# Spacing the Pool engine's indirect record stores with small memsets counted on a semaphore

A Trainium2 kernel in raw Bass, reviewed for correctness before it was run.

## The reference

~~~python
import numpy as np
import jax
import jax.numpy as jnp
def _softmax(x, axis=-1):
    return jax.nn.softmax(x, axis=axis)
def _gelu(x):
    return jax.nn.gelu(x, approximate=True)
def _silu(x):
    return jax.nn.silu(x)
def _sigmoid(x):
    return jax.nn.sigmoid(x)
def _layernorm(x, axis=-1, eps=1e-05):
    m = jnp.mean(x, axis=axis, keepdims=True)
    v = jnp.var(x, axis=axis, keepdims=True)
    return (x - m) / jnp.sqrt(v + eps)
def _scatter_add(tgt, idx, src, axis=0):
    return tgt.at[idx].add(src)
def _segment_sum(src, seg, n):
    return jax.ops.segment_sum(src, seg, n)
kernel_name = 'mk_gnn_resnorm_d4_gnn_r32_e615af'
def setup_inputs(seed: int=0):
    np.random.seed(seed)
    _w = jnp.asarray
    def _rec_inputs():
        import jax
        import jax.numpy as jnp
        _gk = jax.random.key(seed)
        x = -0.000202 + 1 * jax.random.normal(jax.random.fold_in(_gk, 1), (3125, 64), jnp.float32)
        _s = jax.random.randint(jax.random.fold_in(_gk, 2), (25000,), 0, 3125, jnp.int32)
        _d = jax.random.randint(jax.random.fold_in(_gk, 3), (25000,), 0, 3125, jnp.int32)
        _loop = jnp.arange(3125, dtype=jnp.int32)
        src = jnp.concatenate([_s, _d, _loop])
        dst = jnp.concatenate([_d, _s, _loop])
        _o = jnp.argsort(dst, stable=True)
        src = src[_o]
        dst = dst[_o]
        edge_attr_32 = 0.000196303 + 1.00016 * jax.random.normal(jax.random.fold_in(_gk, 12), (53125, 32), jnp.float32)
        edge_type_3 = jax.random.randint(jax.random.fold_in(_gk, 14), (53125,), 0, 3, jnp.int32)
        edge_weight = jax.random.uniform(jax.random.fold_in(_gk, 15), (53125,), jnp.float32, 0.0, 0.999998)
        return (x, src, dst, edge_attr_32, edge_type_3, edge_weight)
    x, src, dst, edge_attr_32, edge_type_3, edge_weight = _rec_inputs()
    def _L0_gnn_setup():
        import jax, jax.numpy as jnp
        import numpy as np
        N_NODES = 3125
        N_EDGES = 50000
        C = 64
        L = 3
        BN_EPS = 1e-05
        def _bn(h, g, b):
            return g * (h * (1.0 / np.sqrt(1.0 + BN_EPS))) + b
        key = jax.random.key(seed)
        ks = jax.random.split(key, 16)
        x = jax.random.normal(ks[0], (N_NODES, C), dtype=jnp.float32)
        edge_index = jax.random.randint(ks[1], (2, N_EDGES), 0, N_NODES, dtype=jnp.int32)
        s = 1.0 / np.sqrt(C)
        W1 = jax.random.normal(ks[2], (L, C, C), dtype=jnp.float32) * s
        b1 = jnp.zeros((L, C), dtype=jnp.float32)
        g1 = jnp.ones((L, C), dtype=jnp.float32)
        be1 = jnp.zeros((L, C), dtype=jnp.float32)
        W2 = jax.random.normal(ks[3], (L, C, C), dtype=jnp.float32) * s
        b2 = jnp.zeros((L, C), dtype=jnp.float32)
        g2 = jnp.ones((L, C), dtype=jnp.float32)
        be2 = jnp.zeros((L, C), dtype=jnp.float32)
        bn_g = jnp.ones((L, C), dtype=jnp.float32)
        bn_be = jnp.zeros((L, C), dtype=jnp.float32)
        eps = jnp.zeros((L,), dtype=jnp.float32)
        return {'x': x, 'edge_index': edge_index, 'eps': eps, 'W1': W1, 'b1': b1, 'g1': g1, 'be1': be1, 'W2': W2, 'b2': b2, 'g2': g2, 'be2': be2, 'bn_g': bn_g, 'bn_be': bn_be}
    _L0_gnn_all = _L0_gnn_setup()
    _L0_gnn_in = {k: v for k, v in _L0_gnn_all.items() if k in ('eps', 'W1', 'b1', 'g1', 'be1', 'W2', 'b2', 'g2', 'be2', 'bn_g', 'bn_be')}
    del _L0_gnn_all
    def _L1_gnn_setup():
        import jax, jax.numpy as jnp
        import numpy as np
        N_NODES = 50000
        N_EDGES = 25000
        F_X = 64
        F_E = 32
        H = 128
        F_OUT = 64
        def scatter_mean(vals, idx, num_segments):
            s = jax.ops.segment_sum(vals, idx, num_segments=num_segments)
            cnt = jax.ops.segment_sum(jnp.ones((vals.shape[0],), dtype=vals.dtype), idx, num_segments=num_segments)
            return s / jnp.maximum(cnt, 1.0)[:, None]
        key = jax.random.key(seed)
        ks = jax.random.split(key, 12)
        x = jax.random.normal(ks[0], (N_NODES, F_X), dtype=jnp.float32)
        edge_index = jax.random.randint(ks[1], (2, N_EDGES), 0, N_NODES)
        edge_attr = jax.random.normal(ks[2], (N_EDGES, F_E), dtype=jnp.float32)
        def lin(k, fan_in, fan_out):
            kw, kb = jax.random.split(k)
            bound = 1.0 / np.sqrt(fan_in)
            W = jax.random.uniform(kw, (fan_in, fan_out), minval=-bound, maxval=bound, dtype=jnp.float32)
            b = jax.random.uniform(kb, (fan_out,), minval=-bound, maxval=bound, dtype=jnp.float32)
            return (W, b)
        W1, b1 = lin(ks[3], F_X + F_E, H)
        W2, b2 = lin(ks[4], H, F_OUT)
        W3, b3 = lin(ks[5], F_X + F_OUT, H)
        W4, b4 = lin(ks[6], H, F_OUT)
        return {'x': x, 'edge_index': edge_index, 'edge_attr': edge_attr, 'W1': W1, 'b1': b1, 'W2': W2, 'b2': b2, 'W3': W3, 'b3': b3, 'W4': W4, 'b4': b4}
    _L1_gnn_all = _L1_gnn_setup()
    _L1_gnn_in = {k: v for k, v in _L1_gnn_all.items() if k in ('W1', 'b1', 'W2', 'b2', 'W3', 'b3', 'W4', 'b4')}
    del _L1_gnn_all
    def _L2_gnn_setup():
        import jax, jax.numpy as jnp
        import numpy as np
        N, E, D_IN, HEAD, HD = (3125, 50000, 64, 4, 16)
        REL = 64
        NEG_SLOPE = 0.01
        key = jax.random.key(seed)
        ks = jax.random.split(key, 8)
        init = lambda k, shape, fan: jax.random.normal(k, shape, jnp.float32) / np.sqrt(fan)
        return {'x': jax.random.normal(ks[0], (N, D_IN), jnp.float32), 'src': jax.random.randint(ks[1], (E,), 0, N), 'dst': jax.random.randint(ks[2], (E,), 0, N), 'Wl': init(ks[3], (D_IN, HEAD * HD), D_IN), 'bl': jnp.zeros((HEAD * HD,), jnp.float32), 'Wa': init(ks[4], (2 * HD, 1), 2 * HD), 'ba': jnp.zeros((1,), jnp.float32), 'Wd': init(ks[5], (D_IN, REL), D_IN), 'bd': jnp.zeros((REL,), jnp.float32), 'Wf': init(ks[6], (3 * REL, 1), 3 * REL), 'bf': jnp.zeros((1,), jnp.float32)}
    _L2_gnn_all = _L2_gnn_setup()
    _L2_gnn_in = {k: v for k, v in _L2_gnn_all.items() if k in ('Wl', 'bl', 'Wa', 'ba', 'Wd', 'bd', 'Wf', 'bf')}
    del _L2_gnn_all
    def _L3_gnn_setup():
        import jax, jax.numpy as jnp
        import numpy as np
        N_NODES = 50000
        N_EDGES = 25000
        D = 64
        N_REL = 3
        BN_EPS = 1e-05
        key = jax.random.key(seed)
        ks = jax.random.split(key, 6)
        h = jax.random.normal(ks[0], (N_NODES, D), dtype=jnp.float32)
        src = jax.random.randint(ks[1], (N_EDGES,), 0, N_NODES, dtype=jnp.int32)
        dst = jax.random.randint(ks[2], (N_EDGES,), 0, N_NODES, dtype=jnp.int32)
        rel_type = jax.random.randint(ks[3], (N_EDGES,), 0, N_REL, dtype=jnp.int32)
        norm = jax.random.uniform(ks[4], (N_EDGES,), dtype=jnp.float32)
        weight = jax.random.normal(ks[5], (N_REL, D, D), dtype=jnp.float32) * (2.0 / D) ** 0.5
        gamma = jnp.ones((D,), dtype=jnp.float32)
        beta = jnp.zeros((D,), dtype=jnp.float32)
        return {'h': h, 'src': src, 'dst': dst, 'rel_type': rel_type, 'norm': norm, 'weight': weight, 'gamma': gamma, 'beta': beta}
    _L3_gnn_all = _L3_gnn_setup()
    _L3_gnn_in = {k: v for k, v in _L3_gnn_all.items() if k in ('weight', 'gamma', 'beta')}
    del _L3_gnn_all
    return {'x': x, 'src': src, 'dst': dst, 'edge_attr_32': edge_attr_32, 'edge_type_3': edge_type_3, 'edge_weight': edge_weight, 'L0_gnn_eps': _L0_gnn_in['eps'], 'L0_gnn_W1': _L0_gnn_in['W1'], 'L0_gnn_b1': _L0_gnn_in['b1'], 'L0_gnn_g1': _L0_gnn_in['g1'], 'L0_gnn_be1': _L0_gnn_in['be1'], 'L0_gnn_W2': _L0_gnn_in['W2'], 'L0_gnn_b2': _L0_gnn_in['b2'], 'L0_gnn_g2': _L0_gnn_in['g2'], 'L0_gnn_be2': _L0_gnn_in['be2'], 'L0_gnn_bn_g': _L0_gnn_in['bn_g'], 'L0_gnn_bn_be': _L0_gnn_in['bn_be'], 'L1_gnn_W1': _L1_gnn_in['W1'], 'L1_gnn_b1': _L1_gnn_in['b1'], 'L1_gnn_W2': _L1_gnn_in['W2'], 'L1_gnn_b2': _L1_gnn_in['b2'], 'L1_gnn_W3': _L1_gnn_in['W3'], 'L1_gnn_b3': _L1_gnn_in['b3'], 'L1_gnn_W4': _L1_gnn_in['W4'], 'L1_gnn_b4': _L1_gnn_in['b4'], 'L2_gnn_Wl': _L2_gnn_in['Wl'], 'L2_gnn_bl': _L2_gnn_in['bl'], 'L2_gnn_Wa': _L2_gnn_in['Wa'], 'L2_gnn_ba': _L2_gnn_in['ba'], 'L2_gnn_Wd': _L2_gnn_in['Wd'], 'L2_gnn_bd': _L2_gnn_in['bd'], 'L2_gnn_Wf': _L2_gnn_in['Wf'], 'L2_gnn_bf': _L2_gnn_in['bf'], 'L3_gnn_weight': _L3_gnn_in['weight'], 'L3_gnn_gamma': _L3_gnn_in['gamma'], 'L3_gnn_beta': _L3_gnn_in['beta']}
def reference(x, src, dst, edge_attr_32, edge_type_3, edge_weight, L0_gnn_eps, L0_gnn_W1, L0_gnn_b1, L0_gnn_g1, L0_gnn_be1, L0_gnn_W2, L0_gnn_b2, L0_gnn_g2, L0_gnn_be2, L0_gnn_bn_g, L0_gnn_bn_be, L1_gnn_W1, L1_gnn_b1, L1_gnn_W2, L1_gnn_b2, L1_gnn_W3, L1_gnn_b3, L1_gnn_W4, L1_gnn_b4, L2_gnn_Wl, L2_gnn_bl, L2_gnn_Wa, L2_gnn_ba, L2_gnn_Wd, L2_gnn_bd, L2_gnn_Wf, L2_gnn_bf, L3_gnn_weight, L3_gnn_gamma, L3_gnn_beta):
    import jax
    import jax.numpy as jnp
    def _L0_gnn_ref(x, edge_index, eps, W1, b1, g1, be1, W2, b2, g2, be2, bn_g, bn_be):
        import jax, jax.numpy as jnp
        import numpy as np
        N_NODES = 3125
        N_EDGES = 50000
        C = 64
        L = 3
        BN_EPS = 1e-05
        def _bn(h, g, b):
            return g * (h * (1.0 / np.sqrt(1.0 + BN_EPS))) + b
        src, dst = (edge_index[0], edge_index[1])
        for i in range(L):
            agg = jax.ops.segment_sum(x[src], dst, num_segments=N_NODES)
            h = (1.0 + eps[i]) * x + agg
            h = jax.nn.relu(_bn(h @ W1[i] + b1[i], g1[i], be1[i]))
            h = jax.nn.relu(_bn(h @ W2[i] + b2[i], g2[i], be2[i]))
            x = _bn(h, bn_g[i], bn_be[i])
            if i < L - 1:
                x = jax.nn.relu(x)
        return x
    def _L1_gnn_ref(x, edge_index, edge_attr, W1, b1, W2, b2, W3, b3, W4, b4):
        import jax, jax.numpy as jnp
        import numpy as np
        N_NODES = 50000
        N_EDGES = 25000
        F_X = 64
        F_E = 32
        H = 128
        F_OUT = 64
        def scatter_mean(vals, idx, num_segments):
            s = jax.ops.segment_sum(vals, idx, num_segments=num_segments)
            cnt = jax.ops.segment_sum(jnp.ones((vals.shape[0],), dtype=vals.dtype), idx, num_segments=num_segments)
            return s / jnp.maximum(cnt, 1.0)[:, None]
        row, col = (edge_index[0], edge_index[1])
        h = jnp.concatenate([x[row], edge_attr], axis=1)
        h = jax.nn.relu(h @ W1 + b1)
        h = h @ W2 + b2
        agg = scatter_mean(h, col, x.shape[0])
        g = jnp.concatenate([x, agg], axis=1)
        g = jax.nn.relu(g @ W3 + b3)
        return g @ W4 + b4
    def _L2_gnn_ref(x, src, dst, Wl, bl, Wa, ba, Wd, bd, Wf, bf):
        import jax, jax.numpy as jnp
        import numpy as np
        N, E, D_IN, HEAD, HD = (3125, 50000, 64, 4, 16)
        REL = 64
        NEG_SLOPE = 0.01
        hx = x @ Wd + bd
        hs, hd_ = (hx[src], hx[dst])
        e = jnp.tanh(jnp.concatenate([hs, hd_, hs - hd_], axis=-1) @ Wf + bf)
        sign = jnp.sign(e)
        h = (x @ Wl + bl).reshape(N, HEAD, HD)
        sf = sign[:, :, None] * h[src]
        z = jnp.concatenate([sf, h[dst]], axis=-1)
        alpha = jax.nn.leaky_relu(jnp.squeeze(z @ Wa + ba, -1), NEG_SLOPE)
        amax = jax.ops.segment_max(alpha, dst, num_segments=N)
        amax = jnp.where(jnp.isfinite(amax), amax, 0.0)
        aexp = jnp.exp(alpha - amax[dst])
        denom = jax.ops.segment_sum(aexp, dst, num_segments=N)
        num = jax.ops.segment_sum(aexp[:, :, None] * sf, dst, num_segments=N)
        out = num / jnp.maximum(denom, 1e-16)[:, :, None]
        return out.reshape(N, HEAD * HD)
    def _L3_gnn_ref(h, src, dst, rel_type, norm, weight, gamma, beta):
        import jax, jax.numpy as jnp
        import numpy as np
        N_NODES = 50000
        N_EDGES = 25000
        D = 64
        N_REL = 3
        BN_EPS = 1e-05
        proj = jnp.einsum('nd,rdo->rno', h, weight)
        msg = proj[rel_type, src] * norm[:, None]
        Swh = jax.ops.segment_sum(msg, dst, num_segments=h.shape[0])
        mean = jnp.mean(h, axis=0)
        var = jnp.mean((h - mean) ** 2, axis=0)
        h_bn = (h - mean) * jax.lax.rsqrt(var + BN_EPS) * gamma + beta
        return jax.nn.relu(h_bn + Swh)
    edge_index = jnp.stack([src, dst])
    x = _layernorm(x + _L0_gnn_ref(x, edge_index, L0_gnn_eps, L0_gnn_W1, L0_gnn_b1, L0_gnn_g1, L0_gnn_be1, L0_gnn_W2, L0_gnn_b2, L0_gnn_g2, L0_gnn_be2, L0_gnn_bn_g, L0_gnn_bn_be), axis=-1)
    x = _layernorm(x + _L1_gnn_ref(x, edge_index, edge_attr_32, L1_gnn_W1, L1_gnn_b1, L1_gnn_W2, L1_gnn_b2, L1_gnn_W3, L1_gnn_b3, L1_gnn_W4, L1_gnn_b4), axis=-1)
    x = _layernorm(x + _L2_gnn_ref(x, src, dst, L2_gnn_Wl, L2_gnn_bl, L2_gnn_Wa, L2_gnn_ba, L2_gnn_Wd, L2_gnn_bd, L2_gnn_Wf, L2_gnn_bf), axis=-1)
    x = _layernorm(x + _L3_gnn_ref(x, src, dst, edge_type_3, edge_weight, L3_gnn_weight, L3_gnn_gamma, L3_gnn_beta), axis=-1)
    return x
_drawn_inputs = setup_inputs
def setup_inputs(seed=0):
    import zlib
    import numpy as np
    out = dict(_drawn_inputs(seed))
    spreads = {'L0_gnn_eps': (0.0, 0.597),
     'L0_gnn_b1': (0.0, 0.1),
     'L0_gnn_g1': (1.0, 0.2),
     'L0_gnn_be1': (0.0, 0.1),
     'L0_gnn_b2': (0.0, 0.1),
     'L0_gnn_g2': (1.0, 0.2),
     'L0_gnn_be2': (0.0, 0.1),
     'L0_gnn_bn_g': (1.0, 0.2),
     'L0_gnn_bn_be': (0.0, 0.1),
     'L2_gnn_bl': (0.0, 0.1),
     'L2_gnn_bd': (0.0, 0.1),
     'L3_gnn_gamma': (1.0, 0.2),
     'L3_gnn_beta': (0.0, 0.539)}
    factors = {'edge_attr_32': 3.594, 'L1_gnn_b1': 6.529, 'L1_gnn_b2': 3.251, 'L2_gnn_Wa': 4.845}
    for name, (base, spread) in spreads.items():
        noise = np.random.default_rng([zlib.crc32(name.encode()), seed]).standard_normal(out[name].shape)
        drawn = base * np.exp(spread * noise) if base else spread * noise
        out[name] = jnp.asarray(drawn.astype(out[name].dtype))
    for name, factor in factors.items():
        out[name] = (out[name] * factor).astype(out[name].dtype)
    return out
~~~

## The kernel before

This version passed the check below.

Parts that the change does not touch are left out, as marked.

~~~python
import math
from contextlib import ExitStack, contextmanager
import concourse.bass as bass
from concourse import mybir
from concourse.alu_op_type import AluOpType as ALU
F32 = mybir.dt.float32
I32 = mybir.dt.int32
BF16 = mybir.dt.bfloat16
F16 = mybir.dt.float16
U16 = mybir.dt.uint16
ACT = mybir.ActivationFunctionType
AX = mybir.AxisListType.X
N = 3125
C = 64
E_EDGES = 53125
FE = 32
HID = 128
HEADS, HD = 4, 16
RELS = 3
TILE = 128
WIN = 32
NP_, NT = 125, 25
BANK = 512
STEP = BANK - WIN
NB = -(-N // STEP)
HALF = 8
BODY = 2 * HALF
T_GIVEN = -(-E_EDGES // (TILE * BODY)) * BODY
BLOCKS = -(-N // WIN)
T_SORTED = -(-(T_GIVEN + BLOCKS) // BODY) * BODY
CH = 4
NCH = -(-NT // CH)
ROW2 = C + 2 * HEADS + 2
FAR = 1 << 20
BIG = 1.0e30
NEG_SLOPE = 0.01
BN_C = 1.0 / (1.0 + 1e-05) ** 0.5
N_LOADS = 20
N_CONSTS = 11
ARENA = 35200
NA = 9
NH = 8
SLOTS = 128
SB = NT + 1
BLOCK_ROWS = SLOTS * SB
REC = 4 + FE
QUARTER = T_GIVEN // 4
CHUNK = 13
RANKED = (QUARTER, T_GIVEN - QUARTER)
MAGIC = 12582912.0
PIECES = 3
YP = PIECES * C + 4
# ... lines 53 to 103 left out
def build(nc, I, out):
    def dram(name, shape, dt=F32):
        return nc.dram_tensor(name, shape, dt, kind="Internal").ap()
# ... lines 107 to 123 left out
    with ExitStack() as ctx:
        def sb(name, shape, dt=F32):
            return ctx.enter_context(nc.sbuf_tensor(name, shape, dt))
        TM = T_SORTED
# ... lines 128 to 156 left out
        stat = sb("stat", [NP_, 4, NT])
        bnst = sb("bnst", [C, 8])
        bn_sum = sb("bn_sum", [C, NCH])
        ps = ctx.enter_context(nc.psum_tensor("ps", [128, 8 * BANK], F32))
# ... lines 161 to 243 left out
        UW = C + HEADS + 1
# ... lines 245 to 264 left out
        NK = SB * HEADS
        ROW = C + HEADS
# ... lines 267 to 345 left out
        START = ("rank_in", "padded", "params", "consts", "dve", "ranked", "counted", "flag", "filed0", "filed1")
        sems = {name: ctx.enter_context(nc.semaphore(name)) for name in START}
        by_branch = []
        branch_sems = {}
        def sem(name):
            if name in sems:
                return sems[name]
            if name not in branch_sems:
                if len(branch_sems) == len(by_branch):
                    by_branch.append(ctx.enter_context(nc.semaphore(f"branch{len(by_branch)}")))
# ... lines 356 to 364 left out
        PARTS = ((0, 16), (16, NT))
# ... lines 366 to 370 left out
        V, A, M = nc.vector, nc.scalar.activation, nc.tensor.matmul
# ... lines 372 to 406 left out
        def pool_start(pool):
            g = nc.gpsimd
            g.memset(padding, 0.0).then_inc(sem("consts"), 1)
            pool.wait_ge(sem("consts"), 1)
# ... lines 411 to 648 left out
        def pool_gather(pool, E, s, table, width):
            with pool.Fori(0, E.rounds) as i:
                for h in range(2):
                    pool.wait_ge(sem(f"staged{h}"), E.staged(s, i))
                    pool.sem_inc(sem("gather_started"), 1)
                    for k in range(HALF):
                        nc.gpsimd.indirect_dma_start(
                            out=rows[:, h, k, 0:width], out_offset=None, in_=table,
                            in_offset=bass.IndirectOffsetOnAxis(ap=stage[:, h, k:k + 1], axis=0))\
# ... lines 658 to 1366 left out
        def pool_va(pool, E):
# ... lines 1368 to 1370 left out
            for c in range(E.nc):
                nc.gpsimd.indirect_dma_start(
                    out=winv[0:E.ch, c, :], out_offset=None, in_=va_tab,
                    in_offset=bass.IndirectOffsetOnAxis(ap=base_i[0:E.ch, c:c + 1], axis=0))\
# ... lines 1375 to 1510 left out
        PAIRS = [(c, j) for c in range(NCH) for j in range(0, chunk(c), 2)]
# ... lines 1512 to 1552 left out
        def act_rel(act, E):
# ... lines 1554 to 1568 left out
            act.wait_ge(sem("bn_mean"), 1)
            A(y1[0:C, 0:N], xt[:, :], ACT.Square, bias=bnst[:, 1:2], accum_out=bnst[:, 2:3])\
                .then_inc(sem("bn_square"), 1)
            act.wait_ge(sem("bn_var"), 1)
            A(bnst[:, 4:5], bnst[:, 3:4], ACT.Sqrt).then_inc(sem("bn_sd"), 1)
            with act.Fori(0, E.rounds) as i:
                for h in range(2):
                    act.wait_ge(sem(f"scattered5{h}"), i + 2)
                    stage_next(5, rel_i, i, h)
            for step in range(NCH + 2):
                if step < NCH:
                    c = step
                    act.wait_ge(sem("hbn"), c + 1)
                    A(y1[0:C, cols(c)], y1[0:C, cols(c)], ACT.Relu, bias=bnst[:, 7:8])\
                        .then_inc(sem("relu_out"), 1)
                if step >= 2:
# ... lines 1585 to 1589 left out
        def dve_rel(dve, chain, E):
            dve.wait_ge(sem("back_ev"), 3 * NCH)
            chain(V.tensor_reduce(bnst[:, 0:1], xt[:, :], AX, ALU.add))
            V.tensor_scalar(bnst[:, 1:2], bnst[:, 0:1], -1.0 / N, None, ALU.mult).then_inc(sem("bn_mean"), 1)
            dve.wait_ge(sem("bn_square"), 1)
            V.tensor_scalar(bnst[:, 3:4], bnst[:, 2:3], 1.0 / N, 1e-05, ALU.mult, ALU.add)\
                .then_inc(sem("bn_var"), 1)
            dve.wait_ge(sem("bn_sd"), 1)
            chain(V.reciprocal(bnst[:, 5:6], bnst[:, 4:5]))
            chain(V.tensor_tensor(bnst[:, 6:7], bnst[:, 5:6], prm[0:C, P_GAMMA:P_GAMMA + 1], ALU.mult))
            V.scalar_tensor_tensor(out=bnst[:, 7:8], in0=bnst[:, 1:2], scalar=bnst[:, 6:7],
                                   in1=prm[0:C, P_BETA:P_BETA + 1], op0=ALU.mult, op1=ALU.add)\
                .then_inc(sem("bn_ready"), 1)
# ... lines 1603 to 1611 left out
            for step in range(NCH + 1):
                if step < NCH:
                    c = step
                    V.scalar_tensor_tensor(out=y1[0:C, cols(c)], in0=xt[:, cols(c)], scalar=bnst[:, 6:7],
                                           in1=agg[0:C, cols(c)], op0=ALU.mult, op1=ALU.add)\
                        .then_inc(sem("hbn"), 1)
# ... lines 1618 to 1642 left out
        TG = T_GIVEN
# ... lines 1644 to 1647 left out
        RECORD = 4 + FE
# ... lines 1649 to 1659 left out
        def dve_sort(dve, chain):
# ... lines 1661 to 1664 left out
            V.memset(empty_i[:, :, 1:2], FAR).then_inc(sem("empty_ready"), 1)
            chain(V.tensor_scalar(lower, iota_f[:, :], pidx_f[:, 0:1], None, ALU.is_gt))
            chain(V.tensor_scalar(blk_i, dst_i[:, 0:TG], WIN.bit_length() - 1, None, ALU.logical_shift_right))
            chain(V.tensor_copy(blk, blk_i))
            chain(V.memset(place, 0.0))
            chain(V.memset(rest[:, 840:850], 0.0))
            with chain.loop(BLOCKS, 13) as i:
                chain(V.tensor_scalar(member, blk, at_blk, None, ALU.is_equal))
                chain(V.tensor_tensor_scan(rank, member, member, 0.0, ALU.add, ALU.bypass))
                V.tensor_copy(held, rank[:, TG - 1:TG]).then_inc(sem("held"), 1)
                dve.wait_ge(sem("held_sums"), i + 1)
                chain(V.tensor_scalar(before, bank(0, 1), first, -1.0, ALU.add, ALU.add))
                chain(V.tensor_scalar(full, bank(0, 1, 1), float(TILE - 1), None, ALU.add))
                chain(V.tensor_scalar(rank, rank, before, None, ALU.add))
                chain(V.tensor_tensor(rank, rank, member, ALU.mult))
                chain(V.tensor_tensor(place, place, rank, ALU.add))
                chain(V.tensor_copy(full_i, full))
                chain(V.tensor_scalar(full_i, full_i, 7, None, ALU.logical_shift_right))
                chain(V.tensor_scalar(full_i, full_i, 7, None, ALU.logical_shift_left))
                chain(V.tensor_copy(full, full_i))
                chain(V.tensor_tensor(first, first, full, ALU.add))
                chain(V.tensor_scalar(at_blk, at_blk, 1.0, None, ALU.add))
            chain(V.tensor_scalar(spare, pidx_f[:, 0:1], float(T_SORTED * TILE), None, ALU.add))
            chain(V.tensor_scalar(member, blk, float(FAR // WIN), spare, ALU.is_equal, ALU.mult))
            chain(V.tensor_tensor(place, place, member, ALU.add))
            V.tensor_copy(place_i, place).then_inc(sem("places"), 1)
            E = ordered
            for c in range(E.nc):
                dve.wait_ge(sem("dst_tr"), c + 1)
                V.tensor_copy(dst_tm[0:E.ch, c, :], bank(3 + c % 2, TILE)[0:E.ch, :])\
                    .then_inc(sem("dst_tr_ev"), 1)
            dve.wait_ge(sem("dst_tr_ev"), E.nc)
            dve_min_max(dve, chain, E)
        def pe_sort(pe):
            pe.wait_ge(sem("fb_consts"), 3)
            pe.wait_ge(sem("empty_ready"), 1)
            with pe.Fori(0, BLOCKS) as i:
                pe.wait_ge(sem("held"), i + 1)
                M(bank(0, 1), lower, held, start=True, stop=True, skip_group_check=True)
                M(bank(0, 1, 1), ones[:, :], held, start=True, stop=True, skip_group_check=True)\
                    .then_inc(sem("held_sums"), 1)
            with pe.Fori(0, T_SORTED // HALF) as i:
                pe.wait_ge(sem("rec_back"), i * 16 + 16)
                for k in range(HALF):
                    ins = nc.tensor.transpose(bank(1 + k // 4, TILE, (k % 4) * TILE)[0:FE, :],
                                              rec[:, k, 4:RECORD], ident[:, :])
                ins.then_inc(sem("attr_tr"), 1)
            for c in range(ordered.nc):
                pe.wait_ge(sem("dst_back"), 1)
                if c >= 2:
                    pe.wait_ge(sem("dst_tr_ev"), c - 1)
                nc.tensor.transpose(bank(3 + c % 2, TILE)[0:ordered.ch, :],
                                    dst_f[:, c * ordered.ch:(c + 1) * ordered.ch], ident[:, :])\
                    .then_inc(sem("dst_tr"), 1)
        def act_sort(act):
            act.wait_ge(sem("consts"), N_CONSTS)
            act.wait_ge(sem("fb_consts"), 3)
            act.wait_ge(sem("edges_in"), 64)
            act.wait_ge(sem("places"), 1)
            act.sem_inc(sem("rec_free"), 1)
            with act.Fori(0, T_GIVEN // HALF) as i:
                act.wait_ge(sem("rec_free"), i + 1)
                eight = bass.ds(i * HALF, HALF)
                A(place_st, place_i[:, eight], ACT.Copy).then_inc(sem("rec_cols"), 1)
                for f, of in enumerate((src_i, dst_i, rel_i)):
                    A(rec_i[:, :, f], of[:, eight], ACT.Copy).then_inc(sem("rec_cols"), 1)
                A(rec[:, :, 3], wgt[:, eight], ACT.Copy).then_inc(sem("rec_cols"), 1)
            with act.Fori(0, T_SORTED // HALF) as i:
                act.wait_ge(sem("rec_back"), i * 16 + 16)
                eight = bass.ds(i * HALF, HALF)
                for f, to in enumerate((src_i, dst_i, rel_i)):
                    A(to[:, eight], rec_i[:, :, f], ACT.Copy)
                A(dst_f[:, eight], rec_i[:, :, 1], ACT.Copy)
                A(wgt[:, eight], rec[:, :, 3], ACT.Copy)
                act.wait_ge(sem("attr_tr"), i + 1)
                act.wait_ge(sem("attr_stored"), i * 16 + 16)
                A(attr_s, ps[0:FE, BANK:3 * BANK], ACT.Copy).then_inc(sem("attr_back"), 1)
            act.wait_ge(sem("attr_back"), T_SORTED // HALF + 1)
            act.wait_ge(sem("attr_stored"), 16 * (T_SORTED // HALF + 1))
            act.sem_inc(sem("dst_back"), 1)
        def sp_sort(sp):
            sp.wait_ge(sem("counted"), 4)
            sp.wait_ge(sem("padded"), 16 * NT + 16)
            for k in range(2):
                sp.wait_ge(sem(f"filed{k}"), 16 * CHUNK * len(range(k, QUARTER // CHUNK, 2)))
            sp.sem_inc(sem("fb_start"), 1)
            for to, of in ((src_i[:, 0:T_GIVEN], "src_e"), (dst_i[:, 0:T_GIVEN], "dst_e"),
                           (rel_i[:, 0:T_GIVEN], "rel_e"), (wgt[:, 0:T_GIVEN], "wgt_e")):
                sp.dma_start(to, I[of]).then_inc(sem("edges_in"), 16)
            sp.wait_ge(sem("empty_ready"), 1)
            with sp.Fori(0, T_SORTED // HALF + 1) as i:
                sp.dma_start(records[bass.ds(i * (HALF * TILE), HALF * TILE), :]
                             .rearrange("(k p) f -> p k f", p=TILE), empty).then_inc(sem("emptied"), 16)
            with sp.Fori(0, T_GIVEN // HALF) as i:
                sp.wait_ge(sem("rec_free"), i + 1)
                sp.dma_start(rec[:, :, 4:RECORD], I["attr_r"][bass.ds(i * (HALF * TILE), HALF * TILE), :]
                             .rearrange("(k p) f -> p k f", p=TILE)).then_inc(sem("rec_attr"), 16)
            sp.wait_ge(sem("rec_free"), T_GIVEN // HALF + 1)
            sp.sem_inc(sem("attr_back"), 1)
            sp.sem_inc(sem("attr_stored"), 16)
            with sp.Fori(0, T_SORTED // HALF) as i:
                at = sp.snap(i * (HALF * TILE), min_val=0, max_val=(T_SORTED - HALF) * TILE)
                sp.wait_ge(sem("attr_back"), i + 1)
                sp.dma_start(rec, records[bass.ds(at, HALF * TILE), :]
                             .rearrange("(k p) f -> p k f", p=TILE)).then_inc(sem("rec_back"), 16)
                sp.wait_ge(sem("attr_back"), i + 2)
                sp.sem_inc(sem("gather_started"), 1)
                sp.dma_start(attr_sorted[:, bass.ds(at, HALF * TILE)], attr_s)\
                    .then_inc(sem("attr_stored"), 16)
            sp.wait_ge(sem("attr_stored"), 16 * (T_SORTED // HALF + 1))
        def pool_sort(pool):
            g = nc.gpsimd
            pool.wait_ge(sem("fb_start"), 1)
            g.memset(src_i[:, T_GIVEN:TM + BODY], 0).then_inc(sem("fb_consts"), 1)
            g.memset(rel_i[:, T_GIVEN:TM + BODY], 0).then_inc(sem("fb_consts"), 1)
            g.memset(rows[:, :, :, C:C + 1], 1.0).then_inc(sem("fb_consts"), 1)
            pool.wait_ge(sem("emptied"), 16 * (T_SORTED // HALF + 1))
            with pool.Fori(0, T_GIVEN // HALF) as i:
                pool.wait_ge(sem("rec_attr"), i * 16 + 16)
                pool.wait_ge(sem("rec_cols"), i * 5 + 5)
                pool.sem_inc(sem("gather_started"), 1)
                for k in range(HALF):
                    nc.gpsimd.indirect_dma_start(
                        out=records, out_offset=bass.IndirectOffsetOnAxis(ap=place_st[:, k:k + 1], axis=0),
                        in_=rec[:, k, :], in_offset=None).then_inc(sem("scattered_rec"), 16)
                pool.wait_ge(sem("scattered_rec"), i * (16 * HALF) + 16 * HALF)
                pool.sem_inc(sem("rec_free"), 1)
        def fits(eng):
            eng.wait_ge(sem("flag"), 1)
            return eng.value_load(flag[0:1, 0:1], min_val=0, max_val=1)
        def sp_passes(sp, E):
            sp_gin(sp, E)
            sp_edge(sp, E)
            sp_att_tables(sp, E)
            sp_signs(sp, E)
            sp_va(sp, E)
            sp_soft(sp, E)
            sp_rel(sp, E)
            sp_out(sp)
        def pool_passes(pool, E):
            pool_gin(pool, E)
            pool_edge(pool, E)
            pool_att_tables(pool, E)
            pool_gather(pool, E, 4, att_tab, ROW2)
            pool_va(pool, E)
            pool_rel(pool, E)
        def act_passes(act, E):
            act_gin(act, E)
            act_edge(act, E)
            act_att_tables(act, E)
            act_signs(act, Chain(act, sem("act")), E)
            act_va(act, E)
            act_soft(act, E)
            act_rel(act, E)
        def dve_passes(dve, chain, E):
            dve_edges(dve, chain, E)
            dve_gin(dve, chain, E)
            dve_edge(dve, chain, E)
            dve_att_tables(dve, chain, E)
            dve_signs(dve, chain, E)
            dve_va(dve, chain, E)
            dve_soft(dve, chain, E)
            dve_rel(dve, chain, E)
        def pe_passes(pe, E):
            pe_edges(pe, E)
            pe_gin(pe, E)
            pe_edge(pe, E)
            pe_att_tables(pe, E)
            pe_signs(pe, E)
            pe_va(pe, E)
            pe_soft(pe, E)
            pe_rel(pe, E)
        def last_tile(d):
            return min((83 * d + 103) // 5, T_GIVEN - 1)
        def last_chunk(d):
            return last_tile(d) // CHUNK
        def groups(d):
            return [range(4 * g, min(4 * g + 4, SB)) for g in range(7)]
        def sb_tiles(g):
            return range(4 * g, min(4 * g + 4, NT))
        def pool_records(pool, part):
            if part == 0:
                pool.wait_ge(sem("ranked"), 3)
                pool.wait_ge(sem("padded"), 16 * NT + 16)
            else:
                pool.wait_ge(sem("places_made"), 1)
            for c in (range(QUARTER // CHUNK), range(QUARTER // CHUNK, T_GIVEN // CHUNK))[part]:
                if part:
                    pool.wait_ge(sem(f"rec_in{((c + 1) * CHUNK - 1) // QUARTER}"), 16)
                if c >= 2:
                    pool.wait_ge(sem(f"filed{c % 2}"), 16 * CHUNK * (c // 2))
                for t in range(c * CHUNK, (c + 1) * CHUNK):
                    nc.gpsimd.indirect_dma_start(
                        out=recs, out_offset=bass.IndirectOffsetOnAxis(ap=slot_row[:, t:t + 1], axis=0),
                        in_=rec_in[:, t, :], in_offset=None).then_inc(sem(f"filed{c % 2}"), 16)
        OPEN = 4
        READY = 5 * CH
        LAST_E1 = 40
        DEGREES = 36
        STEPS = 26 * 2 + NT + 6
        LN1_AT = 26 * 2 + NT - 1 - 12 + 5
        PX_AT = 26 * 2 + NT
        def at_step(l, p):
            return p + 1 if l == 0 else 26 * l + max(p, OPEN - 1)
        def block_at_place(l, p):
            return NT - 1 - p if l == 2 else p
        def placed(l, g):
            return [p for p in range(NT) if at_step(l, p) == g]
        def tail_at(l, g, part):
            for i in range(NCH):
                c = NCH - 1 - i if l == 2 else i
                p = NT - 1 - tiles(c)[0] if l == 2 else tiles(c)[-1]
                if at_step(l, p) + (1 if l == 0 else 2) + part == g:
                    return i, c
            return None, None
        def sp_shadow(sp):
            for q in range(1, 4):
                if q == 2:
                    sp.wait_ge(sem("places_made"), 1)
                sp_quarter(sp, q)
            sp.wait_ge(sem("weights_made"), 7)
            for to, of in ((w3_rows[C:C + 1, :], b23[:, :]), (watt[C + 1:C + 2, :], batt[:, :]),
                           (xt_rows[C + 1:C + 2, :], ones[0:NT, 0:NP_]), (w1a_rows[C + 1:C + 2, :], I["b1_row"])):
                sp.dma_start(to, of).then_inc(sem("rows_in"), 16)
            ahead = 0
            for step in range(NT + 1):
                if step < NT:
                    d = step
                    for c in range(max(0, last_chunk(d) - 1), last_chunk(d) + 1):
                        sp.wait_ge(sem(f"filed{c % 2}"), 16 * CHUNK * (c // 2 + 1))
                    if d >= 2:
                        sp.wait_ge(sem("ids_made"), d - 1)
                        sp.wait_ge(sem("attr_packed"), d - 1)
                    sp.dma_start(recd[d % 2], block_rows(d)).then_inc(sem(f"block_in{d % 2}"), 16)
                    filed = (last_chunk(d) + 1) * CHUNK * REC
                    while ahead < NA and ahead + 2 <= d and (ahead + 1) * NT * SLOTS // 2 <= filed:
                        sp.wait_ge(sem(f"adj_stored{ahead % 2}"), 16 * ((d - 2 - ahead % 2) // 2 + 1))
                        sp_adjacency(sp, ahead)
                        ahead += 1
                if step >= 1:
                    d = step - 1
                    sp.wait_ge(sem("adj_made"), 7 * d + 7)
                    sp.dma_start(adj_out[d], adj[d % 2].rearrange("p s n -> p (s n)"))\
                        .then_inc(sem(f"adj_stored{d % 2}"), 16)
                    sp.wait_ge(sem("hot"), 7 * d + 7)
                    sp.dma_start(hot_out[d], hot_d[d % 2].rearrange("p j n -> p (j n)"))\
                        .then_inc(sem(f"hot_stored{d % 2}"), 16)
                    sp.wait_ge(sem("ids_turned"), d + 1)
                    sp.dma_start(ids_out[d].rearrange("k (j e) -> (k j) e", e=SLOTS), idrow[d % 2])\
                        .then_inc(sem(f"ids_stored{d % 2}"), 16)
                    if d < NT - 1:
                        sp_e1(sp, d)
                if step >= 2:
                    sp_segments(sp, step - 2)
            sp_segments(sp, NT - 1)
            for half in range(2):
                sp.wait_ge(sem(f"adj_stored{half}"), 16 * (NT // 2 + 1 - half))
            for b in range(ahead, NT):
                if b >= NA:
                    sp.wait_ge(sem("z_mm"), NT + b - NA + 1)
                sp_adjacency(sp, b)
            sp_e1(sp, NT - 1)
            sp_degrees(sp)
            for b in reversed(range(NT - NA)):
                sp.wait_ge(sem("z_mm"), 2 * NT + (NT - 1 - b) - NA + 1)
                sp_adjacency(sp, b)
        def sp_segments(sp, d):
            sp.wait_ge(sem("seg_made"), d + 1)
            for k in range(HEADS):
                sp.dma_start(seg_out[d, k * SB:(k + 1) * SB, :], seg[d % 2]).then_inc(sem(f"seg_stored{d % 2}"), 16)
        def sp_adjacency(sp, b):
            sp.dma_start(adj_in[b % NA].rearrange("p s n -> p (s n)"), adj_out[b]).then_inc(sem(f"adj_back{b % NA}"), 16)
        def adj_landed(l, b):
            if l == 1:
                return 16 * (b // NA + 1)
            top = max(e for e in range(NT) if e % NA == b % NA)
            return 16 * (top // NA + 1 + (top - b) // NA)
        def sp_e1(sp, d):
            for half, (a, b) in enumerate(((0, 16), (16, SB))):
                sp.wait_ge(sem("e1_made"), 8 * d + ((4, 8) if d < NT - 1 else (4, 7))[half])
                sp.dma_start(e1_out[d][:, a * HID:b * HID], e1_buf[:, a * HID:b * HID])\
                    .then_inc(sem(f"e1_stored{half}"), 16)
        def dve_shadow(dve, chain):
            chain(V.tensor_scalar(block_at, iota_f[:, 0:NT], float(NP_), None, ALU.mult))
            chain(V.tensor_scalar(eps1[:, :], prm[:, P_EPS:P_EPS + 3], 1.0, None, ALU.add))
            for k in range(2):
                chain(V.memset(yp[k][:, :, PIECES * C:YP], 1.0))
            for c in range(NCH):
                dve_left(dve, -1, c, c)
                dve_low(dve, -1, c, c)
            for step in range(STEPS):
                if step < NT:
                    d = step
                    dve.wait_ge(sem(f"block_in{d % 2}"), 16 * (d // 2 + 1))
                    if d >= 2:
                        dve.wait_ge(sem("turned"), d - 1)
                    got = recd[d % 2].rearrange("p (j f) -> p j f", f=REC)
                    got_i = recd[d % 2].bitcast(I32).rearrange("p (j f) -> p j f", f=REC)
                    ids = idt[d % 2]
                    at = -float(NP_ * d)
                    V.tensor_tensor(ids[:, 1, 0:NT], got_i[:, 0:NT, 0], block_at, ALU.subtract)
                    V.tensor_scalar(ids[:, 1, NT:SB], got_i[:, NT:SB, 0], at, None, ALU.add)
                    chain(V.tensor_scalar(ids[:, 0, :], got_i[:, :, 1], at, 511.0, ALU.add, ALU.min))
                    chain(V.tensor_scalar(ids[:, 1, :], ids[:, 1, :], 511.0, None, ALU.min))
                    V.scalar_tensor_tensor(out=ids[:, 2, :], in0=got_i[:, :, 2], scalar=128.0, in1=ids[:, 1, :],
                                           op0=ALU.mult, op1=ALU.add)
                    V.tensor_copy(w_all[:, d, :], got[:, :, 3]).then_inc(sem("ids_made"), 1)
                    if d >= 2:
                        dve.wait_ge(sem("adj_mm"), 7 * (d - 1))
                        dve.wait_ge(sem(f"hot_stored{d % 2}"), 16 * (d // 2))
                    dve_hot(d, [NT])
                    for g in range(7):
                        dve_hot(d, sb_tiles(g)).then_inc(sem("hot"), 1)
                if 1 <= step <= NT:
                    d = step - 1
                    dve.wait_ge(sem("ids_turned"), d + 1)
                    if d >= 2:
                        dve.wait_ge(sem(f"seg_stored{d % 2}"), 64 * (d // 2))
                    ends = idrow[d % 2][0:SB, :]
                    V.tensor_tensor(seg[d % 2][:, 128:255], ends[:, 1:128], ends[:, 0:127], ALU.not_equal)
                    chain(V.tensor_tensor(seg[d % 2][:, 255:256], ends[:, 0:1], ends[:, 127:128], ALU.not_equal))
                    V.tensor_scalar(seg[d % 2][:, 0:1], seg[d % 2][:, 255:256], -BIG, None, ALU.mult)
                    V.tensor_scalar(seg[d % 2][:, 1:128], seg[d % 2][:, 128:255], -BIG, None, ALU.mult)\
                        .then_inc(sem("seg_made"), 1)
                if 2 <= step <= NT + 1:
                    dve_z(dve, chain, 0, step - 2)
                for l in range(3):
                    dve_tail(dve, chain, l, step)
                for l in (1, 2):
                    for p in placed(l, step - 1):
                        dve_z(dve, chain, l, p)
                if step == DEGREES:
                    dve_degrees(dve, chain)
                if 0 <= step - LN1_AT < 3:
                    ln1_head(chain, 0, step - LN1_AT)
                if step == LN1_AT + 4:
                    ln1_end(dve, chain, 0)
                if step == PX_AT + 1:
                    dve_px_left(dve, 0)
                if step == PX_AT + 3:
                    for k in range(3):
                        ln1_head(chain, 1, k)
        def dve_hot(d, js):
            for j in js:
                V.tensor_scalar(hot_s[d % 2][:, j, :], iota16[:, :], idt[d % 2][:, 1, j:j + 1], None, ALU.is_equal)
            for j in js:
                ins = V.tensor_scalar(hot_d[d % 2][:, j, :], iota16[:, :], idt[d % 2][:, 0, j:j + 1], None,
                                      ALU.is_equal)
            return ins
        def pe_shadow(pe):
            for c in range(NCH):
                pe_y(pe, -1, c, c)
            for step in range(STEPS):
                if step < NT:
                    d = step
                    pe.wait_ge(sem("ids_made"), d + 1)
                    pe.wait_ge(sem("attr_packed"), d + 1)
                    if d >= 1:
                        pe.wait_ge(sem("attr_turned"), d)
                        pe.wait_ge(sem("e1_made"), 8 * d)
                    nc.tensor.transpose(bank(0, SLOTS)[0:3 * SB, :], idt[d % 2].rearrange("p k j -> p (k j)"),
                                        ident[:, :])
                    for g, js in enumerate(groups(d)):
                        m = FE * len(js)
                        to = bank(0, SLOTS, 128 * (g + 1)) if g < 3 else bank(1, SLOTS, 128 * (g - 3))
                        ins = nc.tensor.transpose(to[0:m, :], attc[:, g * 128:g * 128 + m], ident[:, :])
                    ins.then_inc(sem("turned"), 1)
                    for g in range(7):
                        n = 7 * d + g
                        pe.wait_ge(sem("hot"), n + 1)
                        if n >= 2:
                            pe.wait_ge(sem("adj_made"), n - 1)
                        for k, j in enumerate(sb_tiles(g)):
                            to = bank(4 + n % 2, SLOTS, k * SLOTS)
                            ins = M(to, hot_s[d % 2][:, j, :], hot_d[d % 2][:, j, :], start=True, stop=j != d,
                                    skip_group_check=True)
                            if j == d:
                                ins = M(to, hot_s[d % 2][:, NT, :], hot_d[d % 2][:, NT, :], start=False, stop=True,
                                        skip_group_check=True)
                        if g == 6:
                            for j in range(SB):
                                ins = M(bank(4 + n % 2, 1, 256 + j), hot_d[d % 2][:, j, :], one16[:, 0:1], start=True,
                                        stop=True, skip_group_check=True)
                        ins.then_inc(sem("adj_mm"), 1)
                if step < NT - 1:
                    pe.wait_ge(sem("attr_turned"), step + 1)
                    pe_e1_half(pe, step, 0)
                if 1 <= step <= NT:
                    d = step - 1
                    pe.wait_ge(sem("adj_made"), 7 * d + 7)
                    pe.wait_ge(sem("z_read"), d)
# ... lines 2056 to 2334 left out
        LAG = 3
# ... lines 2336 to 2398 left out
        OUT, EVICT, ROOT, SCALED, TURN, TURNED, HUP, HIGH, LEFT, MID, LOW = 3, 4, 9, 11, 13, 15, 17, 19, 21, 23, 25
        E_STEPS = 7 * (NT + 1) + LAG + 2 + LOW + 1
# ... lines 2401 to 2528 left out
        def pool_edge2(pool):
            for s in range(G7):
# ... lines 2531 to 2534 left out
                if s >= NH:
                    pool.wait_ge(sem("act_summed"), s - NH + 1)
                nc.gpsimd.tensor_copy(hot_e[s % NH][:, 0:len(js), :], hot_in[d % 2][:, js[0]:js[0] + len(js), :])\
                    .then_inc(sem("dst_hot"), 1)
        def act_watt(act):
# ... lines 2540 to 2656 left out
        HS, HD_, HN = 2, 4, 3
# ... lines 2658 to 3057 left out
        def act_rel2(act):
# ... lines 3059 to 3074 left out
            act.wait_ge(sem("bn_mean"), 1)
            A(y1[0:C, 0:N], xt[:, :], ACT.Square, bias=bnst[:, 1:2], accum_out=bnst[:, 2:3])\
                .then_inc(sem("bn_square"), 1)
            act.wait_ge(sem("bn_var"), 1)
            A(bnst[:, 4:5], bnst[:, 3:4], ACT.Sqrt).then_inc(sem("bn_sd"), 1)
            act_norm(act, 3, LN4)
        def pool_rel2(pool):
            for q in range(G4):
# ... lines 3083 to 3086 left out
                x = xrel[q % 3].rearrange("p t j f -> p t (j f)")
                nc.gpsimd.tensor_tensor(x[:, 1, 0:m], x[:, 0, 0:m], hi(x[:, 0, :])[:, 0:m], ALU.subtract)\
                    .then_inc(sem("r_left"), 1)
                pool.wait_ge(sem("r_left"), q + 1)
                nc.gpsimd.tensor_tensor(x[:, 2, 0:m], x[:, 1, 0:m], hi(x[:, 1, :])[:, 0:m], ALU.subtract)\
                    .then_inc(sem("r_low"), 1)
        def dve_rel2(dve, chain):
# ... lines 3094 to 3100 left out
            for n in range(len(PAIRS)):
# ... lines 3102 to 3115 left out
                if n == len(PAIRS) - 2:
                    dve.wait_ge(sem("back_ev"), 3 * NCH)
                    chain(V.tensor_reduce(bnst[:, 0:1], bn_sum[:, :], AX, ALU.add))
                    V.tensor_scalar(bnst[:, 1:2], bnst[:, 0:1], -1.0 / N, None, ALU.mult).then_inc(sem("bn_mean"), 1)
            def bn_step(step):
                if step == 1:
                    dve.wait_ge(sem("bn_square"), 1)
                    V.tensor_scalar(bnst[:, 3:4], bnst[:, 2:3], 1.0 / N, 1e-05, ALU.mult, ALU.add)\
                        .then_inc(sem("bn_var"), 1)
                elif step == 2:
                    dve.wait_ge(sem("bn_sd"), 1)
                    chain(V.reciprocal(bnst[:, 5:6], bnst[:, 4:5]))
                    chain(V.tensor_tensor(bnst[:, 6:7], bnst[:, 5:6], prm[0:C, P_GAMMA:P_GAMMA + 1], ALU.mult))
                    chain(V.scalar_tensor_tensor(out=bnst[:, 7:8], in0=bnst[:, 1:2], scalar=bnst[:, 6:7],
                                                 in1=prm[0:C, P_BETA:P_BETA + 1], op0=ALU.mult, op1=ALU.add))
                    for k in range(2):
                        ins = V.tensor_scalar(tabn[0:C, 1, k * C:(k + 1) * C], ident[0:C, 0:C], bnst[:, 6 + k:7 + k],
                                              None, ALU.mult)
                    ins.then_inc(sem("bn_diag"), 1)
# ... lines 3135 to 3209 left out
        def _(sp):
# ... lines 3211 to 3213 left out
            with sp.Else(), branch(sorted_sems):
                sp_sort(sp)
                sp_passes(sp, ordered)
        @block.gpsimd
        def _(pool):
            pool_start(pool)
# ... lines 3220 to 3300 left out
def kernel(**inputs):
# ... lines 3302 to 3306 left out
    args = {k[3:]: nc.dram_tensor(k, v.shape, mybir.dt.from_np(v.dtype), kind="ExternalInput").ap()
            for k, v in arrays.items()}
    out = nc.dram_tensor("out", [N, C], F32, kind="ExternalOutput").ap()
# ... lines 3310 to 3313 left out
~~~

## The change

The change puts a short GpSimd memset after each indirect store of an edge-record tile in `pool_records`, so that consecutive descriptor-generating instructions are spaced out within a chunk of 13. The memset clears `bnst`, a small SBUF tensor that is not needed until the final batch norm. Each memset increments `spaced`, and the next one waits until all earlier ones are complete. The count runs on from the first quarter of tiles (part 0) to the rest (part 1).

~~~diff
--- before.py
+++ after.py
@@ -1856,8 +1856,12 @@
                 for t in range(c * CHUNK, (c + 1) * CHUNK):
                     nc.gpsimd.indirect_dma_start(
                         out=recs, out_offset=bass.IndirectOffsetOnAxis(ap=slot_row[:, t:t + 1], axis=0),
                         in_=rec_in[:, t, :], in_offset=None).then_inc(sem(f"filed{c % 2}"), 16)
+                    if t % CHUNK < CHUNK - 1:
+                        if t > 0:
+                            pool.wait_ge(sem("spaced"), t - t // CHUNK)
+                        nc.gpsimd.memset(bnst[:, :], 0.0).then_inc(sem("spaced"), 1)
         OPEN = 4
         READY = 5 * CH
         LAST_E1 = 40
         DEGREES = 36
~~~

## The check

The check is the build for the chip, then a run in the instruction-level simulator with its race detector on. The run must end, and the outputs must be finite and agree with the reference within bounds. The ways it can end:

A. it passes
B. a data race: two accesses to the same memory (SBUF, PSUM or DRAM) that nothing orders, a PSUM bank conflict among them
C. a semaphore race: a wait that different increments can meet, or an increment or clear that is not ordered with a wait and can change what the wait sees
D. deadlock or hang: instructions wait on each other for ever, whether the build finds the cycle, the simulator stops, or the run times out
E. NaN or inf turns up in an output or on the way
F. wrong values: finite, but they differ from the reference by more than the check allows
G. a read of memory that was never written or still holds another tile's data, or an access out of bounds
H. the build refuses the kernel: no space, an operand or instruction that the hardware rules do not allow, or a check of the builder such as low-precision accumulation
I. the chip stops the program with an error

## The review, before the run

**Loop numbers.** `T_GIVEN` is 26 * 16 = 416, `QUARTER` is 104 and `CHUNK` is 13. Part 0 covers chunks 0 to 7 and part 1 covers chunks 8 to 31. Each chunk issues 12 memsets, so part 0 gives 96 increments and both parts give 384. At t = 13c + r the wait asks for `t - t // CHUNK` = 12c + r, exactly the number of memsets before it. The arithmetic holds if one semaphore serves both parts and nothing else increments it.

**Which semaphore `spaced` is.** This place deserves the least trust. `sem(name)` returns a fixed semaphore only for names in `START`. Any other name takes an entry of `by_branch` through `branch_sems`, and that pool of semaphores is reused by the two branches. `START` holds `filed0` and `filed1`, but the change does not add `spaced`.

Part 0 must run before the branch. `sp_sort`, on the other path, waits for `filed{k}` at `16 * CHUNK * len(range(k, QUARTER // CHUNK, 2))`, which is part 0's share. Apart from the new `spaced`, part 0 itself waits only on `ranked`, `padded`, `filed0` and `filed1`, all `START` names. Part 1 waits on `places_made` and `rec_in1` to `rec_in3`, which are branch names.

So part 0 asks for `sem("spaced")` outside a branch. The `branch` helper is not shown. As a context manager it presumably restores an empty table on exit, and then `spaced` receives `by_branch[0]`. SP is shown before Pool, so `by_branch[0]` already belongs to SP's first new name in each branch. In the sorted branch that is `fb_start`. In the other branch it is probably `rec_in1`, from `sp_quarter(sp, 1)`.

**Consequence of the sharing.** `fits` needs only `flag`, and no visible line makes `flag` depend on part 0. SP can therefore enter its branch and start a load that adds 16 to this semaphore while Pool is still issuing 104 indirect stores. A wait such as `spaced >= 40` can then be met by DMA increments instead of memsets. Conversely, `pool.wait_ge(sem("rec_in1"), 16)` can be met by part 0's 96 increments before the quarter has landed. The Trainium skill's "DMA: Bandwidth & Descriptors" page gives the same hazard for shared DMA semaphores: a reached count does not say whose work is done.

**Second consequence.** If the branch has its own table, `spaced` in part 1 is a new semaphore at 0. At t = 104 the wait asks for 104 - 8 = 96 before that branch's first memset, so Pool would stop for ever. The load's increment and the `rec_in1` wait both come before that point, so a semaphore report should come first. If the helper leaves the last table in place, the collision moves to a later name and the hang comes first.

**`bnst`.** The shown uses are all in the relation stage: `dve_rel`, `dve_rel2`, `act_rel` and `act_rel2`. Successive memsets are ordered by the `spaced` waits. The last one has no direct wait, but later Pool work such as the copies that increment `dst_hot` completes after it, and the final stage should depend on those. The values are rewritten before use. Safe, given one private semaphore.

**Indirect stores.** `slot_row`, `rec_in`, `recs` and the `filed{c % 2}` counts are unchanged. The added memset touches none of their bytes.

**Shapes and rules.** A GpSimd memset of fp32 `[64, 8]` in SBUF is legal and touches no PSUM. A count of 384 is only a problem if it is shared.

**Build.** At most one more branch semaphore is allocated. The total is not visible, so the limit on semaphores leaves a small risk.

**Numerics.** No arithmetic changes. Wrong values would need an early read of `rec_in`.

Chances: A 9%, B 6%, C 47%, D 30%, E 1%, F 2%, G 1%, H 4%, I 0%.

Forecast: C

## The result

The version failed with a semaphore race.

~~~text
SemaphoreRace: SP (I-115) increments semaphore 110:branch0 from 22 to 38 and is not ordered after Pool (I-1561)'s wait for it >= 1, which can be met by Pool (I-1556) (incremented it to 1) and also by this update: on hardware the wait may pass after either.
~~~

## The repair

A later version passed the same check. Against the failing version:

~~~diff
--- before.py
+++ after.py
@@ -1851,21 +1851,21 @@
             for c in (range(QUARTER // CHUNK), range(QUARTER // CHUNK, T_GIVEN // CHUNK))[part]:
                 if part:
                     pool.wait_ge(sem(f"rec_in{((c + 1) * CHUNK - 1) // QUARTER}"), 16)
                 if c >= 2:
                     pool.wait_ge(sem(f"filed{c % 2}"), 16 * CHUNK * (c // 2))
                 for t in range(c * CHUNK, (c + 1) * CHUNK):
                     nc.gpsimd.indirect_dma_start(
                         out=recs, out_offset=bass.IndirectOffsetOnAxis(ap=slot_row[:, t:t + 1], axis=0),
                         in_=rec_in[:, t, :], in_offset=None).then_inc(sem(f"filed{c % 2}"), 16)
-                    if t % CHUNK < CHUNK - 1:
-                        if t > 0:
-                            pool.wait_ge(sem("spaced"), t - t // CHUNK)
+                    if part and t % CHUNK < CHUNK - 1:
+                        if t > QUARTER:
+                            pool.wait_ge(sem("spaced"), t - t // CHUNK - (QUARTER - QUARTER // CHUNK))
                         nc.gpsimd.memset(bnst[:, :], 0.0).then_inc(sem("spaced"), 1)
         OPEN = 4
         READY = 5 * CH
         LAST_E1 = 40
         DEGREES = 36
         STEPS = 26 * 2 + NT + 6
         LN1_AT = 26 * 2 + NT - 1 - 12 + 5
         PX_AT = 26 * 2 + NT
         def at_step(l, p):
~~~

## Why

**The fault.** In part 0, which runs outside either branch, the added lines name a semaphore:

- `pool.wait_ge(sem("spaced"), t - t // CHUNK)`
- `nc.gpsimd.memset(bnst[:, :], 0.0).then_inc(sem("spaced"), 1)`

`sem` returns a private semaphore only for the names in `START`. Any other name takes an entry of `by_branch`, picked by its place in the current `branch_sems` table. `START` does not contain `spaced`, and every semaphore that part 0 of `pool_records` used before the change is in it: `ranked`, `padded`, `filed0`, `filed1`.

The message names the semaphore `branch0`, so in part 0 `spaced` was the first entry of `by_branch`. Inside a branch, that entry belongs to some other name.

**How the message comes about.**

1. The first memset, at t = 0, has no wait and brings the semaphore to 1. This is Pool I-1556.
2. At t = 1 the wait is for 1 - 0 = 1. No other t gives 1, so this is Pool I-1561.
3. SP I-115 adds 16 to the same semaphore, from 22 to 38. Nothing orders it after the wait at t = 1, so that wait could be met by either increment.

If `spaced` alone had counted up to then, 22 is the memset at t = 22: twelve in chunk 0 and ten in chunk 1. The message does not say who made the 22.

SP's step of 16 fits a DMA. In the sorted path, SP's first name outside `START` is `fb_start`, raised by 1, so the increment probably comes from the other path. `sp_shadow` begins with `sp_quarter(sp, 1)`, and Pool waits for `rec_in1` at 16, so `rec_in1` is the likely name. The body of `sp_quarter` is among the lines left out, so this is an inference.

**The repair.**

- `if part and t % CHUNK < CHUNK - 1:` removes the memsets and waits from part 0. `spaced` is then named only in part 1, which uses branch names already, and gets its own place in that table. This line ends the sharing.
- `if t > QUARTER:` lets t = 104, the first tile of part 1, go without a `spaced` wait.
- The subtracted term `(QUARTER - QUARTER // CHUNK)` is 104 - 8 = 96. At t = 105 the wait is 105 - 8 - 96 = 1, after one memset. The last wait, at t = 414, is 414 - 31 - 96 = 287, after 287 of the 288 memsets.

The last two lines do not remove the reported race. The subtraction is needed because the count must restart once part 0 adds nothing; with it in place, the guard leaves out a wait for 0. Without both, the wait at t = 104 would ask for 96 that no memset supplies.

This cures the race, since the two uses no longer meet on one semaphore. Its price is that the 104 stores of part 0 are no longer spaced.

Adding `"spaced"` to `START` and keeping the old count would probably keep the spacing in both parts: one private semaphore, with part 0 contributing its 96. That is not run.

**Not settled.** The `branch` helper is left out. Whether the failing version would also have stopped at t = 104 is not shown, because the race was reported first. Nothing shown tells whether the spacing had any benefit.

## On a chip

Probably yes, by the code and not by a run on a chip: an early pass of a `spaced` wait does little, but part 0's increments can meet `pool.wait_ge(sem("rec_in1"), 16)`, if that name holds `branch0`, before the records have landed, so Pool could file stale rows. The Trainium skill's "DMA: Bandwidth & Descriptors" page says that two DMAs in flight on one semaphore can let a wait pass before the data it waits for has landed, with stale reads observed on trn2 in one test program; here memsets would fill the count. If the branch table gives `spaced` a fresh semaphore, the wait for 96 at t = 104 would also hang.

## The review in hindsight

The forecast was right. The deciding step was to ask which semaphore the name resolves to: "`START` holds `filed0` and `filed1`, but the change does not add `spaced`." Together with the finding that part 0 must run before the branch, this led to `by_branch[0]`, and the message names exactly that entry, `branch0`.

The review also saw that `fits` waits only for `flag`, so SP could raise the semaphore by 16 while Pool was still in part 0. For a branch with its own table it placed the possible hang at t = 104 after the race; the race was reported, and whether the hang is there is not shown. Its example was a wait for 40, while the tool reported the first wait, for 1; the mechanism is the same. No real flaw shows in the steps that carried the verdict.

## What to carry to other kernels

When semaphores come from a helper that reuses them by scope, check for each new name which scope it is called in and which physical semaphore it receives there. A correct count proves nothing if another name holds the same semaphore and can raise it in the same run, so that the waits can be met by that increment too, with nothing to order it with the waits. A function called once outside a branch and once inside deserves a separate check of both calls, including the value from which the count starts in each.
